# Forward pass with conditioning, selective scan, expert mixtures, LoRA, attention and adapters

A Trainium2 kernel in raw Bass, and a series of changes to it. Each change is traced through the code, then its result is given.

Each stage is a function of the batch index `b` that opens blocks with one program per engine, and semaphores order the engines. On the Vector engine a `Chain` counts finished steps, and `all_but(k)` waits for all but the last `k` of them. In the scan of `mixer` the Tensor engine spreads the B and C rows of each of 16 states into banks 4 to 7 of `ps`, the Scalar engine makes the decays `dA` and copies the C row to `cb`, and the Vector engine forms `ub` and scans it into `hs`. The product of `hs` and `cb` goes into `pr`, row 0 on the Vector engine (counted by `s_pd`) and rows 1 to 3 on GpSimd (counted by `s_pp`). The Tensor engine then sums `pr` over the states in banks 0 to 3, and the scan's working buffers have two slots chosen by `n % 2`.

## The inputs

The reference program's inputs, by name, type and shape:

~~~text
x: float32 [8, 512, 256]
condB_tauraws: float32 [8]
cond_256: float32 [8, 64]
condB_bn2: float32 [8]
cond_1024: float32 [8, 256]
itok_B_0_7: int32 [8]
itok_B_0_6: int32 [8]
L0_cond_tau_ctx: float32 []
L0_cond_Wg: float32 [256, 512]
L0_cond_bg: float32 [256]
L0_cond_Wn1: float32 [64, 256]
L0_cond_bn1: float32 [64]
L0_cond_Wsoma: float32 [256, 256]
L0_cond_bsoma: float32 [256]
L0_cond_Wtemp: float32 [256, 256]
L0_cond_btemp: float32 [256]
L0_cond_Wout: float32 [256, 256]
L0_cond_gamma: float32 [256]
L0_cond_beta: float32 [256]
L0_attn_W_in: float32 [1024, 256]
L0_attn_conv_w: float32 [512, 1, 4]
L0_attn_conv_b: float32 [512]
L0_attn_W_x: float32 [96, 512]
L0_attn_W_dt: float32 [512, 64]
L0_attn_b_dt: float32 [512]
L0_attn_A_raw: float32 [16, 512]
L0_attn_D: float32 [512]
L0_attn_W_out: float32 [256, 512]
L0_cond2_weight: float32 [8, 256, 256]
L0_cond2_bias: float32 [8, 256]
L0_ffn_Wg: float32 [256, 8]
L0_ffn_bg: float32 [8]
L0_ffn_W1: float32 [8, 256, 512]
L0_ffn_b1: float32 [8, 512]
L0_ffn_W2: float32 [8, 512, 256]
L0_ffn_b2: float32 [8, 256]
L1_cond_wi: float32 [1024, 256]
L1_cond_wo: float32 [256, 1024]
L1_cond_common_wi_a: float32 [16, 256]
L1_cond_common_wi_b: float32 [1024, 16]
L1_cond_common_wo_a: float32 [16, 1024]
L1_cond_common_wo_b: float32 [256, 16]
L1_cond_experts_wi_a: float32 [8, 16, 256]
L1_cond_experts_wi_b: float32 [8, 1024, 16]
L1_cond_experts_wo_a: float32 [8, 16, 1024]
L1_cond_experts_wo_b: float32 [8, 256, 16]
L1_attn_Wq: float32 [512, 256]
L1_attn_Wk: float32 [512, 256]
L1_attn_Wv: float32 [2048, 256]
L1_cond2_down_w: float32 [8, 256, 128]
L1_cond2_down_b: float32 [8, 128]
L1_cond2_up_w: float32 [8, 128, 256]
L1_cond2_up_b: float32 [8, 256]
L1_cond2_ln_g: float32 [8, 256]
L1_cond2_ln_b: float32 [8, 256]
L1_ffn_Wg: float32 [256, 32]
L1_ffn_W1: float32 [32, 256, 128]
L1_ffn_W2: float32 [32, 128, 256]
L1_ffn_W3: float32 [32, 256, 128]
L1_ffn_Ws1: float32 [256, 256]
L1_ffn_Ws2: float32 [256, 256]
L1_ffn_Ws3: float32 [256, 256]
~~~

## The kernel

This version passes the check below. Parts that the changes do not touch are left out, as marked.

~~~python
from contextlib import ExitStack
import numpy as np
import concourse.bass as bass
from concourse import mybir
F32 = mybir.dt.float32
BF16 = mybir.dt.bfloat16
I32 = mybir.dt.int32
ALU = mybir.AluOpType
ACT = mybir.ActivationFunctionType
X = mybir.AxisListType.X
P = 128
B = 8
T = 512
TT = T // P
D = 256
DC = D // P
NTR = 8
HN = 64
DI = 512
JI = DI // P
NS = 16
DTR = 64
E0, K0, H0 = 8, 2, 512
JH = H0 // P
FF = 1024
JF = FF // P
R = 16
NH, RH = 8, 64
E1, K1, H1 = 32, 4, 128
ES = 2
CAP = 4 * (B * T * K1) // E1
NW0, NW1 = 3, 6
EPS = 1e-5
GATE_EPS = 1e-9
TEMP = 5.0
class Chain:
    def __init__(self, eng, sem):
        self.eng, self.sem, self.n = eng, sem, 0
    def step(self, ins):
        ins.then_inc(self.sem, 1)
        self.n += 1
    def all_but(self, k):
        if self.n > k:
            self.eng.wait_ge(self.sem, self.n - k)
# ... lines 45 to 47 left out
def build(nc, a, out):
    with ExitStack() as ctx:
        def sb(name, shape, dt=F32, scope=ctx):
            return scope.enter_context(nc.sbuf_tensor(name, shape, dt))
        sems = []
        def sem(name):
            s = ctx.enter_context(nc.semaphore(name))
            sems.append(s)
            return s
        ps = ctx.enter_context(nc.psum_tensor("ps", [P, 8, 512], F32))
# ... lines 58 to 114 left out
        with nc.Block() as block:
            zeroed = ((Wn2, 0.0), (Wdt, 0.0), (Bi, 0.0), (Bo, 0.0), (b2p, 0.0), (h1, 0.0), (dts, 0.0),
                      (gT, 0.0), (low, 0.0), (carry, 0.0), (wgt, 1.0), (epst, EPS), (ones, 1.0), (mean, 1.0 / D))
            @block.gpsimd
            def _(pool):
                for t, v in zeroed:
                    pool.memset(t[:], v).then_inc(masks, 1)
                pool.memset(ident[:, :], 0.0).then_inc(masks, 1)
                pool.memset(tri[:, :], 1.0).then_inc(masks, 1)
                pool.memset(sel[:, :, :], 0.0).then_inc(masks, 1)
                n = len(zeroed) + 3
                pool.wait_ge(masks, n)
                pool.affine_select(out=ident[:, :], in_=ident[:, :], compare_op=ALU.not_equal, fill=1.0,
                                   base=0, pattern=[[-1, P]], channel_multiplier=1).then_inc(masks, 1)
                pool.affine_select(out=tri[:, :], in_=tri[:, :], compare_op=ALU.is_ge, fill=0.0,
                                   base=0, pattern=[[1, P]], channel_multiplier=-1).then_inc(masks, 1)
                n += 2
                for g in range(3):
                    pool.affine_select(out=sel[:, :, :], in_=sel[:, :, :], compare_op=ALU.not_equal, fill=1.0,
                                       base=-32 * g, pattern=[[-1, 2 * NS], [0, P]],
                                       channel_multiplier=1).then_inc(masks, 1)
                    n += 1
                    pool.wait_ge(masks, n)
            @block.sync
            def _(sp):
                for t, name in loads:
                    dst = t if isinstance(t, bass.AP) else t[:]
                    sp.dma_start(dst, a[name]).then_inc(ld, 16)
                sp.dma_start(tau[:, 0:NTR], a["tau"].partition_broadcast(P)).then_inc(ld, 16)
                sp.dma_start(tau[:, NTR:NTR + 1], a["tau_ctx"].partition_broadcast(P)).then_inc(ld, 16)
                sp.dma_start(bn2[:, :], a["bn2"].partition_broadcast(P)).then_inc(ld, 16)
                sp.dma_start(bg0[:, :], a["bg0"].partition_broadcast(P)).then_inc(ld, 16)
                sp.wait_ge(masks, len(zeroed))
                sp.dma_start(Wn2[0:HN, :], a["Wn2"]).then_inc(ld, 16)
                sp.dma_start(Wdt[0:DTR, :], a["Wdt"]).then_inc(ld, 16)
                sp.dma_start(Bi[0:R, :], a["Bic"]).then_inc(ld, 16)
                sp.dma_start(Bo[0:R, :], a["Boc"]).then_inc(ld, 16)
                sp.dma_start(b2p[0:E0, :], a["b2"]).then_inc(ld, 16)
                sp.wait_ge(ld, 16 * (len(loads) + 9))
            @block.scalar
            def _(act):
                act.wait_ge(ld, 16 * (len(loads) + 9))
                act.wait_ge(exps, 1)
                act.activation(alpha[:, :], tau[:, :], ACT.Exp).then_inc(exps, 1)
                act.activation(An[:, :, :], An[:, :, :], ACT.Exp).then_inc(exps, 1)
                act.wait_ge(exps, 4)
                act.activation(blend[:, :, :], blend[:, :, :], ACT.Exp).then_inc(exps, 1)
            @block.vector
            def _(dve):
# ... lines 164 to 166 left out
                for k in (1, 2):
                    ch.step(dve.tensor_copy(Wxbc[:, :, k, :], Wxbc[:, :, 0, :]))
                ch.step(dve.tensor_copy(Wn2r[:, :, :], Wn2[:, :].unsqueeze(2).to_broadcast([P, NTR, P])))
                ch.link(dve.tensor_reduce(bl1[:, :], WoutC[:, :, :], X, ALU.add))
                ch.link(dve.tensor_scalar(bl1[:, :], bl1[:, :], 1.0 / D, None, ALU.mult))
# ... lines 172 to 174 left out
                dve.wait_ge(exps, 3)
                dve.tensor_tensor(blend[:, :, :], blend[:, :, :], bl1[:, :].unsqueeze(2).to_broadcast([P, DC, NTR]),
                                  ALU.subtract).then_inc(exps, 1)
                ch.link(dve.tensor_scalar(alpha[:, :], alpha[:, :], 1.0, None, ALU.add))
# ... lines 179 to 183 left out
                ch.link(dve.tensor_tensor(blend[:, :, :], blend[:, :, :],
                                          bl1[:, :].unsqueeze(2).to_broadcast([P, DC, NTR]), ALU.mult))
        SETUP_SEMS = len(sems)
        c_in = sem("cond_x_loaded")
        c_ctx = sem("cond_context_ready")
        c_h1, c_soma, c_gate, c_mod, c_tg, c_out, c_var = (
            sem("cond_" + n) for n in ("hidden_product", "soma_product", "gate_product", "mod_product",
                                       "temporal_product", "out_product", "variance_product"))
        c_act = sem("cond_act_step")
        c_dve = sem("cond_dve_step")
        c_tempo = sem("cond_temporal_ready")
        c_sg = sem("cond_soma_gated")
        m_xz, m_dt, m_bc, m_dl = (sem("mix_" + n) for n in ("in_product", "dt_product", "bc_product", "delta_product"))
        m_act = sem("mix_act_step")
        m_dve = sem("mix_dve_step")
        m_conv = sem("mix_conv_ready")
        m_split = sem("mix_bc_split")
        s_b, s_c = sem("scan_b_spread"), sem("scan_c_spread")
        s_cc = sem("scan_c_copied")
        s_da = sem("scan_decay_ready")
        s_bm, s_h = sem("scan_input_ready"), sem("scan_state_ready")
        s_pd, s_pp = sem("scan_product_dve"), sem("scan_product_pool")
        s_acc = sem("scan_accumulated")
        s_y = sem("scan_y_ready")
        s_yd = sem("scan_y_step")
        s_o = sem("scan_out_product")
        f_id, f_w = sem("f_subject_loaded"), sem("f_subject_weights")
        f_e = [sem(f"f_expert_weights_{i}") for i in range(NW0)]
        f_y, f_ya = sem("f_y_product"), sem("f_y_ready")
        f_lg, f_st, f_ex, f_gt = sem("f_logits"), sem("f_gate_step"), sem("f_gate_exp"), sem("f_gates_turned")
        f_gc, f_b2, f_yi = sem("f_gates_copied"), sem("f_bias_product"), sem("f_sum_started")
        f_up, f_g, f_dn, f_acc, f_tr = (sem("f_" + n) for n in ("up", "gelu", "down", "accumulated", "turned"))
        l_w, l_lo, l_lc, l_h, l_r = (sem("l_" + n) for n in ("lora_loaded", "low_product", "low_copied", "hidden_product",
                                                             "hidden_relu"))
# ... lines 218 to 237 left out
        def choose(dve, act, ch, gate_exp, logits, probs, tmp, srt, small, E, K, scale):
            def wide(t):
                return t.unsqueeze(2).to_broadcast([P, TT, E])
            ch.link(dve.tensor_reduce(small[:, 0, :], logits, X, ALU.max))
            dve.tensor_tensor(probs, logits, wide(small[:, 0, :]), ALU.subtract).then_inc(gate_exp, 1)
# ... lines 243 to 246 left out
            for t in range(TT):
                ch.step(dve.max(srt[:, t, :], probs[:, t, :]))
            ch.all_but(0)
            kth = srt[:, :, K - 1:K].to_broadcast([P, TT, E])
            ch.link(dve.tensor_tensor(tmp[:, 0], probs, kth, ALU.is_gt))
            ch.link(dve.tensor_tensor(tmp[:, 1], probs, kth, ALU.is_equal))
            ch.link(dve.tensor_reduce(small[:, 2, :], tmp[:, 0], X, ALU.add))
            for t in range(TT):
                ch.step(dve.tensor_tensor_scan(tmp[:, 2, t, :], tmp[:, 1, t, :], tmp[:, 1, t, :], 0.0,
                                               ALU.add, ALU.max))
            ch.all_but(0)
        def conditioner(b):
            with ExitStack() as st:
# ... lines 260 to 262 left out
                gated = sb("gated", [P, DC, T], scope=st)
                mod = sb("mod", [P, NTR, T], scope=st)
                gm = sb("gm", [P, DC, T], scope=st)
                tr = sb("tr", [P, DC, T], scope=st)
# ... lines 267 to 272 left out
                MODB = [5, 6, 7, 0]
                with nc.Block() as block:
                    @block.sync
                    def _(sp):
                        sp.dma_start(x[:, :, :], a["x"][b]).then_inc(c_in, 16)
                    @block.tensor
                    def _(pe):
# ... lines 280 to 289 left out
                        pe.wait_ge(c_act, 1)
                        for d in range(NTR):
                            if d >= 4:
                                pe.wait_ge(c_act, 5 + d - 3)
# ... lines 294 to 299 left out
                        for j in range(DC):
                            product(pe, ps[:, 3 + j, :], [(WoutC[:, k, j * P:(j + 1) * P], sg[:, k, :])
                                                          for k in range(DC)], c_out)
                        pe.wait_ge(c_act, 5 + NTR + DC + DC)
                        product(pe, ps[:, 5, :], [(mean[:, :], sq[:, k, :]) for k in range(DC)], c_var)
                    @block.scalar
                    def _(act):
# ... lines 307 to 312 left out
                        for j in range(DC):
                            act.wait_ge(c_gate, j + 1)
                            act.activation(wg[:, j, :], ps[:, 3 + j, :], ACT.Sigmoid,
                                           bias=bg[:, j:j + 1]).then_inc(c_act, 1)
                        for d in range(NTR):
                            act.wait_ge(c_mod, d + 1)
                            act.activation(mod[:, d, :], ps[:, MODB[d % 4], :], ACT.Sigmoid,
# ... lines 320 to 330 left out
                    def _(dve):
                        ch = Chain(dve, c_dve)
                        dve.wait_ge(c_in, 16)
                        for j in range(DC):
                            dve.tensor_tensor_scan(cx[:, j, :], alpha[:, NTR:NTR + 1].to_broadcast([P, T]), x[:, j, :],
                                                   0.0, ALU.mult, ALU.add).then_inc(c_ctx, 1)
                        dve.wait_ge(c_act, 3 + DC)
                        for j in range(DC):
                            ch.step(dve.tensor_tensor(gated[:, j, :], x[:, j, :], wg[:, j, :], ALU.mult))
                        for d in range(NTR):
                            dve.wait_ge(c_act, 5 + d + 1)
                            for j in range(DC):
                                ch.all_but(1)
                                ch.step(dve.scalar_tensor_tensor(out=gm[:, j, :], in0=mod[:, d, :], scalar=0.5,
                                                                 in1=gated[:, j, :], op0=ALU.add, op1=ALU.mult))
                            for j in range(DC):
                                ch.all_but(1)
                                ch.step(dve.tensor_tensor_scan(tr[:, j, :], alpha[:, d:d + 1].to_broadcast([P, T]),
                                                               gm[:, j, :], 0.0, ALU.mult, ALU.add))
                            for j in range(DC):
                                ch.all_but(1 if d < NTR - 1 or j == 0 else 0)
                                if d == 0:
                                    ins = dve.tensor_scalar(tempo[:, j, :], tr[:, j, :], blend[:, j, d:d + 1], None,
                                                            ALU.mult)
                                else:
                                    ins = dve.scalar_tensor_tensor(out=tempo[:, j, :], in0=tr[:, j, :],
                                                                   scalar=blend[:, j, d:d + 1], in1=tempo[:, j, :],
                                                                   op0=ALU.mult, op1=ALU.add)
                                if d < NTR - 1:
                                    ch.step(ins)
                                else:
                                    ins.then_inc(c_tempo, 1)
                        for j in range(DC):
                            dve.wait_ge(c_act, 5 + NTR + j + 1)
                            dve.tensor_tensor(sg[:, j, :], soma[:, j, :], tg[:, j, :], ALU.mult).then_inc(c_sg, 1)
                        dve.wait_ge(c_act, 5 + NTR + 2 * DC + 1)
                        ch.link(dve.reciprocal(rstd[:, :], std[:, :]))
                        for j in range(DC):
                            ch.step(dve.scalar_tensor_tensor(out=y[:, j, :], in0=ps[:, 3 + j, :], scalar=gamma[:, j:j + 1],
                                                             in1=rstd[:, :], op0=ALU.mult, op1=ALU.mult))
                        for j in range(DC):
                            ch.all_but(1)
                            ch.step(dve.tensor_scalar(y[:, j, :], y[:, j, :], beta[:, j:j + 1], None, ALU.add))
        def mixer(b):
            with ExitStack() as st:
# ... lines 376 to 380 left out
                with ExitStack() as st1:
# ... lines 382 to 385 left out
                    with nc.Block() as block:
                        @block.tensor
                        def _(pe):
                            for j in range(2 * JI):
                                product(pe, ps[:, j, :], [(Win[:, k, j * P:(j + 1) * P], y[:, k, :]) for k in range(DC)],
                                        m_xz)
                            pe.wait_ge(m_act, 3 * JI)
                            product(pe, ps[0:DTR, 0, :], [(Wxd[:, k, :], xs[:, k, :]) for k in range(JI)], m_dt)
                            product(pe, ps[0:96, 1, :], [(Wxbc[:, k, :, :].rearrange("p a b -> p (a b)"), xs[:, k, :])
                                                         for k in range(JI)], m_bc)
                            pe.wait_ge(m_act, 3 * JI + 1)
                            for j in range(JI):
                                product(pe, ps[:, 2 + j, :], [(Wdt[:, j * P:(j + 1) * P], dts[:, :])], m_dl)
                        @block.scalar
                        def _(act):
                            for j in range(JI):
                                act.wait_ge(m_xz, j + 1)
                                act.activation(cv[:, j, :], ps[:, j, :], ACT.Identity, bias=convb[:, j:j + 1],
                                               scale=cw[:, j, 3:4]).then_inc(m_act, 1)
                            for j in range(JI):
                                act.wait_ge(m_xz, JI + j + 1)
                                act.activation(sz[:, j, :], ps[:, JI + j, :], ACT.Silu).then_inc(m_act, 1)
                            for j in range(JI):
                                act.wait_ge(m_conv, j + 1)
                                act.activation(xs[:, j, :], cv[:, j, :], ACT.Silu).then_inc(m_act, 1)
                            act.wait_ge(m_dt, 1)
                            act.activation(dts[0:DTR, :], ps[0:DTR, 0, :], ACT.Copy).then_inc(m_act, 1)
                            act.wait_ge(m_split, 2)
                            act.activation(ab[:, :, :], pre[:, :, :], ACT.Abs).then_inc(m_act, 1)
                            act.wait_ge(m_act, 3 * JI + 2)
                            act.activation(ab[:, :, :], ab[:, :, :], ACT.Exp, scale=-1.0).then_inc(m_act, 1)
                            act.wait_ge(m_act, 3 * JI + 3)
                            act.activation(ab[:, :, :], ab[:, :, :], ACT.Ln, bias=1.0).then_inc(m_act, 1)
                        @block.vector
                        def _(dve):
                            ch = Chain(dve, m_dve)
                            for j0 in range(0, JI, 2):
                                dve.wait_ge(m_act, j0 + 2)
                                for s in (1, 2, 3):
                                    for j in (j0, j0 + 1):
                                        ch.all_but(1 if s < 3 or j == j0 else 0)
                                        ins = dve.scalar_tensor_tensor(
                                            out=cv[:, j, s:T], in0=ps[:, j, 0:T - s], scalar=cw[:, j, 3 - s:4 - s],
                                            in1=cv[:, j, s:T], op0=ALU.mult, op1=ALU.add)
                                        if s < 3:
                                            ch.step(ins)
                                        else:
                                            ins.then_inc(m_conv, 1)
                            dve.wait_ge(m_bc, 1)
                            ch.link(dve.tensor_copy(bc[:, :], ps[0:96, 1, :]))
                            ch.link(dve.tensor_tensor(r1[0:96, :], ps[0:96, 1, :], bc[:, :], ALU.subtract))
                            ch.step(dve.tensor_copy(bc[32:64, :], r1[32:64, :]))
                            ch.link(dve.tensor_copy(bc[64:96, :], r1[64:96, :]))
                            ch.link(dve.tensor_tensor(r1[64:96, :], r1[64:96, :], bc[64:96, :], ALU.subtract))
                            dve.tensor_copy(bc[64:96, :], r1[64:96, :]).then_inc(m_split, 1)
                            for j in range(JI):
                                dve.wait_ge(m_dl, j + 1)
                                ins = dve.tensor_scalar(pre[:, j, :], ps[:, 2 + j, :], bdt[:, j:j + 1], None, ALU.add)
                                if j < JI - 1:
                                    ch.link(ins)
                                else:
                                    ins.then_inc(m_split, 1)
                            dve.wait_ge(m_act, 3 * JI + 4)
                            ch.link(dve.scalar_tensor_tensor(out=dl[:, :, :], in0=pre[:, :, :], scalar=0.0,
                                                             in1=ab[:, :, :], op0=ALU.max, op1=ALU.add))
                            ch.step(dve.tensor_tensor(u[:, :, :], dl[:, :, :], xs[:, :, :], ALU.mult))
                with ExitStack() as st2:
                    dA = sb("dA", [P, 2, JI, T], scope=st2)
                    ub = sb("ub", [P, 2, JI, T], scope=st2)
                    hs = sb("hs", [P, 2, JI, T], scope=st2)
                    pr = sb("pr", [P, 2, JI, T], scope=st2)
                    cb = sb("cb", [P, 2, T], scope=st2)
                    JD = 1
                    with nc.Block() as block:
                        @block.tensor
                        def _(pe):
                            def spread(n):
                                if n >= 2:
                                    pe.wait_ge(s_bm, n - 1)
                                pe.matmul(ps[:, 4 + n % 2, :], sel[:, n, :], bc[:, :], start=True,
                                          stop=True).then_inc(s_b, 1)
                                if n >= 2:
                                    pe.wait_ge(s_cc, n - 1)
                                pe.matmul(ps[:, 6 + n % 2, :], sel[:, NS + n, :], bc[:, :], start=True,
                                          stop=True).then_inc(s_c, 1)
                            def add_up(n):
                                pe.wait_ge(s_pd, n + 1)
                                for j in range(JI):
                                    if j == JD:
                                        pe.wait_ge(s_pp, n + 1)
                                    ins = pe.matmul(ps[:, j, :], ident[:, :], pr[:, n % 2, j, :],
                                                    start=(n == 0), stop=(n == NS - 1))
                                ins.then_inc(s_acc, 1)
                            spread(0)
                            spread(1)
                            for n in range(NS):
                                if n + 2 < NS:
                                    spread(n + 2)
                                add_up(n)
                            pe.wait_ge(s_y, JI)
                            for j in range(DC):
                                product(pe, ps[:, 4 + j, :], [(Wo[:, k, j * P:(j + 1) * P], u[:, k, :])
                                                              for k in range(JI)], s_o)
                        @block.scalar
                        def _(act):
                            for n in range(NS):
                                if n >= 2:
                                    act.wait_ge(s_h, n - 1)
                                for j in range(JI):
                                    act.activation(dA[:, n % 2, j, :], dl[:, j, :], ACT.Exp,
                                                   scale=An[:, j, n:n + 1]).then_inc(s_da, 1)
                                act.wait_ge(s_c, n + 1)
                                if n >= 2:
                                    act.wait_ge(s_pd, n - 1)
                                    act.wait_ge(s_pp, n - 1)
                                act.activation(cb[:, n % 2, :], ps[:, 6 + n % 2, :], ACT.Copy).then_inc(s_cc, 1)
                        @block.vector
                        def _(dve):
                            def into(n):
                                dve.wait_ge(s_b, n + 1)
                                if n >= 2:
                                    dve.wait_ge(s_h, n - 1)
                                dve.tensor_tensor(ub[:, n % 2], u[:, :, :],
                                                  ps[:, 4 + n % 2, :].unsqueeze(1).to_broadcast([P, JI, T]),
                                                  ALU.mult).then_inc(s_bm, 1)
                            def scan(n):
                                dve.wait_ge(s_da, JI * (n + 1))
                                dve.wait_ge(s_bm, n + 1)
                                if n >= 2:
                                    dve.wait_ge(s_pd, n - 1)
                                    dve.wait_ge(s_pp, n - 1)
                                for j in range(JI):
                                    ins = dve.tensor_tensor_scan(hs[:, n % 2, j, :], dA[:, n % 2, j, :],
                                                                 ub[:, n % 2, j, :], 0.0, ALU.mult, ALU.add)
                                ins.then_inc(s_h, 1)
                            def out(n):
                                dve.wait_ge(s_h, n + 1)
                                dve.wait_ge(s_cc, n + 1)
                                if n >= 2:
                                    dve.wait_ge(s_acc, n - 1)
                                dve.tensor_tensor(pr[:, n % 2, 0:JD, :], hs[:, n % 2, 0:JD, :],
                                                  cb[:, n % 2, :].unsqueeze(1).to_broadcast([P, JD, T]),
                                                  ALU.mult).then_inc(s_pd, 1)
                            into(0)
                            for n in range(NS):
                                if n + 1 < NS:
                                    into(n + 1)
                                scan(n)
                                if n >= 1:
                                    out(n - 1)
                            out(NS - 1)
                            dve.wait_ge(s_acc, NS)
                            ch = Chain(dve, s_yd)
                            for j in range(JI):
                                ch.step(dve.scalar_tensor_tensor(out=ub[:, 0, j, :], in0=xs[:, j, :],
                                                                 scalar=Dv[:, j:j + 1], in1=ps[:, j, :],
                                                                 op0=ALU.mult, op1=ALU.add))
                            dve.wait_ge(s_bm, NS)
                            for j in range(JI):
                                dve.wait_ge(s_yd, j + 1)
                                dve.tensor_tensor(u[:, j, :], ub[:, 0, j, :], sz[:, j, :], ALU.mult).then_inc(s_y, 1)
                            for j in range(DC):
                                dve.wait_ge(s_o, j + 1)
                                ch.step(dve.tensor_tensor(x[:, j, :], x[:, j, :], ps[:, 4 + j, :], ALU.add))
                        @block.gpsimd
                        def _(pool):
                            for n in range(NS):
                                pool.wait_ge(s_h, n + 1)
                                pool.wait_ge(s_cc, n + 1)
                                if n >= 2:
                                    pool.wait_ge(s_acc, n - 1)
                                pool.tensor_tensor(pr[:, n % 2, JD:JI, :], hs[:, n % 2, JD:JI, :],
                                                   cb[:, n % 2, :].unsqueeze(1).to_broadcast([P, JI - JD, T]),
                                                   ALU.mult).then_inc(s_pp, 1)
        def first_mixture(b):
            with ExitStack() as st:
                ws = sb("ws", [P, DC * D + DC], scope=st)
                we = sb("we", [P, NW0, DC * H0 + JH * D], scope=st)
                hid = sb("hid", [P, 2, JH, T], scope=st)
                acc = sb("acc", [P, TT, D], scope=st)
                lg = sb("lg", [P, TT, E0], scope=st)
                pb = sb("pb", [P, TT, E0], scope=st)
                tmp = sb("tmp", [P, 3, TT, E0], scope=st)
                srt = sb("srt", [P, TT, 8], scope=st)
                small = sb("small", [P, 4, TT], scope=st)
                gates = sb("gates", [P, TT, E0], scope=st)
                wsub = ws[:, 0:DC * D].rearrange("p (k m) -> p k m", k=DC)
                bsub = ws[:, DC * D:DC * D + DC]
                w1 = [we[:, i, 0:DC * H0].rearrange("p (k m) -> p k m", k=DC) for i in range(NW0)]
                w2 = [we[:, i, DC * H0:].rearrange("p (k m) -> p k m", k=JH) for i in range(NW0)]
                with nc.Block() as block:
                    @block.sync
                    def _(sp):
                        sp.dma_start(ids[0:1, 0:1], a["subject"][b]).then_inc(f_id, 16)
                        for e in range(NW0):
                            sp.dma_start(we[:, e, :], a["E0"][e]).then_inc(f_e[e % NW0], 16)
                        sp.wait_ge(f_id, 16)
                        subject = sp.value_load(ids[0:1, 0:1], min_val=0, max_val=7)
                        sp.dma_start(ws[:, :], a["Wsub"][subject]).then_inc(f_w, 16)
                        for e in range(NW0, E0):
                            sp.wait_ge(f_dn, TT * (e - NW0 + 1))
                            sp.dma_start(we[:, e % NW0, :], a["E0"][e]).then_inc(f_e[e % NW0], 16)
                    @block.tensor
                    def _(pe):
# ... lines 590 to 597 left out
                        def up(e):
                            pe.wait_ge(f_e[e % NW0], 16 * (e // NW0 + 1))
                            for j in range(JH):
                                if e:
                                    pe.wait_ge(f_g, JH * (e - 1) + j + 1)
                                product(pe, ps[:, j, :], [(w1[e % NW0][:, k, j * P:(j + 1) * P], y[:, k, :])
                                                          for k in range(DC)], f_up)
                        def down(e):
                            o = 4 + 2 * (e % 2)
                            pe.wait_ge(f_g, JH * (e + 1))
                            if e >= 2:
                                pe.wait_ge(f_acc, TT * (e - 1))
                            for t in range(TT):
                                product(pe, ps[:, o + t // 2, (t % 2) * D:(t % 2 + 1) * D],
                                        [(hid[:, e % 2, k, t * P:(t + 1) * P], w2[e % NW0][:, k, :])
                                         for k in range(JH)], f_dn)
                        up(0)
                        pe.wait_ge(f_ex, 3)
# ... lines 616 to 633 left out
                    def _(act):
# ... lines 635 to 639 left out
                        def gelu(e):
                            for j in range(JH):
                                act.wait_ge(f_up, JH * e + j + 1)
                                if e >= 2:
                                    act.wait_ge(f_dn, TT * (e - 1))
# ... lines 645 to 647 left out
                        act.wait_ge(f_gt, TT)
                        act.activation(gT[0:E0, :], ps[0:E0, 7, :], ACT.Copy).then_inc(f_gc, 1)
                        act.wait_ge(f_b2, TT)
                        act.activation(acc[:, :, :], ps[:, 4:6, :], ACT.Copy).then_inc(f_yi, 1)
                        for e in range(1, E0):
                            gelu(e)
# ... lines 654 to 690 left out
        def lora_feed_forward(b):
            with ExitStack() as st:
                hid = sb("lhid", [P, JF, T], scope=st)
                with nc.Block() as block:
                    @block.sync
                    def _(sp):
                        subject = sp.value_load(ids[0:1, 0:1], min_val=0, max_val=7)
                        sp.dma_start(Ai[:, :, R:2 * R], a["Aie"][subject]).then_inc(l_w, 16)
                        sp.dma_start(Bi[R:2 * R, :], a["Bie"][subject]).then_inc(l_w, 16)
                        sp.dma_start(Ao[:, :, R:2 * R], a["Aoe"][subject]).then_inc(l_w, 16)
                        sp.dma_start(Bo[R:2 * R, :], a["Boe"][subject]).then_inc(l_w, 16)
                    @block.tensor
                    def _(pe):
                        pe.wait_ge(l_w, 64)
                        product(pe, ps[0:2 * R, 0, :], [(Ai[:, k, :], x[:, k, :]) for k in range(DC)], l_lo)
                        pe.wait_ge(l_lc, 1)
                        for f in range(JF):
                            if f == 7:
                                pe.wait_ge(l_r, 1)
                            product(pe, ps[:, 1 + f % 7, :],
                                    [(wi[:, k, f * P:(f + 1) * P], x[:, k, :]) for k in range(DC)]
                                    + [(Bi[:, f * P:(f + 1) * P], low[:, 0, :])], l_h)
                        pe.wait_ge(l_r, JF)
                        product(pe, ps[0:2 * R, 0, :], [(Ao[:, k, :], hid[:, k, :]) for k in range(JF)], l_lo)
                        pe.wait_ge(l_lc, 2)
                        for j in range(DC):
                            product(pe, ps[:, 2 + j, :],
                                    [(wo[:, k, j * P:(j + 1) * P], hid[:, k, :]) for k in range(JF)]
                                    + [(Bo[:, j * P:(j + 1) * P], low[:, 1, :])], l_o)
                    @block.scalar
                    def _(act):
                        act.wait_ge(l_lo, 1)
                        act.activation(low[0:2 * R, 0, :], ps[0:2 * R, 0, :], ACT.Copy, scale=2.0).then_inc(l_lc, 1)
                        for f in range(JF):
                            act.wait_ge(l_h, f + 1)
                            act.activation(hid[:, f, :], ps[:, 1 + f % 7, :], ACT.Relu).then_inc(l_r, 1)
                        act.wait_ge(l_lo, 2)
                        act.activation(low[0:2 * R, 1, :], ps[0:2 * R, 0, :], ACT.Copy, scale=2.0).then_inc(l_lc, 1)
                        for j in range(DC):
                            act.wait_ge(l_o, j + 1)
                            act.activation(y[:, j, :], ps[:, 2 + j, :], ACT.Copy).then_inc(l_oc, 1)
        def attention(b):
            with ExitStack() as st:
# ... lines 734 to 737 left out
                V = sb("V", [P, TT, NH * D], scope=st)
                with ExitStack() as st1:
                    Wv = sb("Wv", [P, DC, NH * D], scope=st1)
                    with nc.Block() as block:
                        @block.sync
                        def _(sp):
                            sp.dma_start(Wq[:, :, :], a["Wq"]).then_inc(a_pj, 16)
                            sp.dma_start(Wk[:, :, :], a["Wk"]).then_inc(a_s, 16)
                            sp.dma_start(Wv[:, :, :], a["Wv"]).then_inc(a_pv, 16)
                        @block.gpsimd
                        def _(pool):
                            for h in range(NH):
                                o = RH * (1 - h % 2)
                                pool.memset(Qz[o:o + RH, h, :], 0.0).then_inc(a_mx, 1)
                        @block.tensor
                        def _(pe):
# ... lines 754 to 775 left out
                        def _(act):
                            for h in range(NH):
                                o = RH * (h % 2)
                                act.wait_ge(a_tp, h // 2 + 1)
                                act.activation(Qz[o:o + RH, h, :], ps[o:o + RH, h // 2, :], ACT.Copy).then_inc(a_ea, 1)
                            for i in range(0, 4 * TT, 2):
                                t, n = i // 4, i % 4
                                act.wait_ge(a_tp, NH + i + 1)
                                act.activation(V[:, t, n * 512:(n + 1) * 512], ps[:, i % 8, :], ACT.Copy).then_inc(a_ea, 1)
                        @block.vector
                        def _(dve):
                            for j in range(NH // 2):
                                dve.wait_ge(a_tp, NH // 2 + j + 1)
                                dve.tensor_copy(Kt[:, j, :], ps[:, 4 + j, :]).then_inc(a_ev, 1)
                            for i in range(1, 4 * TT, 2):
                                t, n = i // 4, i % 4
                                dve.wait_ge(a_tp, NH + i + 1)
                                dve.tensor_copy(V[:, t, n * 512:(n + 1) * 512], ps[:, i % 8, :]).then_inc(a_ev, 1)
                with ExitStack() as st2:
# ... lines 795 to 800 left out
                    with nc.Block() as block:
                        @block.tensor
                        def _(pe):
# ... lines 804 to 808 left out
                            def turn(h, m):
                                i = TT * h + m
                                pe.wait_ge(p_nm, TT * (h + 1))
                                if i >= 2:
                                    pe.wait_ge(p_ta if m % 2 == 0 else p_td, (i - 2) // 2 + 1)
                                for t in range(TT):
                                    ins = pe.transpose(ps[:, 4 + m % 2, t * P:(t + 1) * P],
# ... lines 816 to 838 left out
                        def _(act):
                            def exps(h):
                                act.wait_ge(p_mx, h + 1)
                                if h >= 2:
                                    act.wait_ge(p_tp, TT * (h - 1))
                                for t in range(TT):
                                    act.activation(pp[:, h % 2, t, :], ps[:, t, :], ACT.Exp, bias=nm[:, h % 2, t:t + 1],
                                                   accum_out=sm[:, h % 2, t:t + 1]).then_inc(p_ex, 1)
                            exps(0)
                            for h in range(NH):
                                if h + 1 < NH:
                                    exps(h + 1)
                                for m in (0, 2):
                                    act.wait_ge(p_tp, TT * h + m + 1)
                                    if h >= 2:
                                        act.wait_ge(p_pv, h - 1)
                                    act.activation(pT[:, h % 2, m, :], ps[:, 4, :], ACT.Copy).then_inc(p_ta, 1)
                        @block.vector
                        def _(dve):
# ... lines 858 to 903 left out
                    def _(sp):
                        sp.dma_start(ids[0:1, 1:2], a["profile"][b]).then_inc(d_id, 16)
                        sp.wait_ge(d_id, 16)
                        profile = sp.value_load(ids[0:1, 1:2], min_val=0, max_val=7)
                        sp.dma_start(wa[:, :], a["Wad"][profile]).then_inc(d_w, 16)
                    @block.tensor
                    def _(pe):
                        pe.wait_ge(d_w, 16)
                        product(pe, ps[:, 0, :], [(down[:, k, :], x[:, k, :]) for k in range(DC)], d_z)
                        pe.wait_ge(d_za, 1)
                        for j in range(DC):
                            product(pe, ps[:, 1 + j, :], [(up[:, j * P:(j + 1) * P], z[:, :])], d_u)
                        pe.wait_ge(d_y, DC)
                        product(pe, ps[:, 3, :], [(mean[:, :], yy[:, k, :]) for k in range(DC)], d_mn)
                        pe.wait_ge(d_sq, DC)
                        product(pe, ps[:, 4, :], [(mean[:, :], sq[:, k, :]) for k in range(DC)], d_var)
                    @block.scalar
                    def _(act):
                        act.wait_ge(d_z, 1)
                        act.activation(z[:, :], ps[:, 0, :], ACT.Relu, bias=bd).then_inc(d_za, 1)
                        for j in range(DC):
                            act.wait_ge(d_yc, j + 1)
                            act.activation(sq[:, j, :], yc[:, j, :], ACT.Square).then_inc(d_sq, 1)
                        act.wait_ge(d_var, 1)
                        act.activation(sd[:, :], ps[:, 4, :], ACT.Sqrt, bias=epst[:, :]).then_inc(d_sd, 1)
# ... lines 929 to 948 left out
        def second_mixture(b):
            with ExitStack() as st:
                NE = E1 + ES
# ... lines 952 to 962 left out
                with nc.Block() as block:
                    @block.sync
                    def _(sp):
                        for e in range(NE):
                            if e >= NW1:
                                sp.wait_ge(g_dn, TT * (e - NW1 + 1))
                            sp.dma_start(we[:, e % NW1, :], a["E1"][e]).then_inc(g_e[e % NW1], 16)
                        sp.wait_ge(g_o, DC)
                        sp.dma_start(out[b], x[:, :, :]).then_inc(g_out, 16)
                        sp.wait_ge(g_out, 16)
# ... lines 973 to 1011 left out
                    def _(act):
                        act.wait_ge(g_ex, 1)
                        act.activation(pb[:, :, :], pb[:, :, :], ACT.Exp).then_inc(g_ex, 1)
                        for e in range(NE):
                            act.wait_ge(g_up, 2 * e + 1)
                            if e >= 2:
                                act.wait_ge(g_hh, e - 1)
                            act.activation(si[:, e % 2, :], ps[:, 2 * (e % 2), :], ACT.Silu).then_inc(g_si, 1)
# ... lines 1020 to 1077 left out
                def _(sp):
                    for s in sems[SETUP_SEMS:]:
                        sp.sem_clear(s)
# ... lines 1081 to 1083 left out
def cols(v):
    return np.asarray(v).reshape(-1, P).T
# ... lines 1086 to 1124 left out
def kernel(**inputs):
# ... lines 1126 to 1129 left out
    aps = {k[3:]: nc.dram_tensor(k, v.shape, mybir.dt.from_np(v.dtype), kind="ExternalInput").ap()
           for k, v in arrays.items()}
    out = nc.dram_tensor("out", (B, P, DC, T), F32, kind="ExternalOutput").ap()
# ... lines 1133 to 1137 left out
~~~

## The check

Each version is built for the chip and then run in the instruction-level simulator with its race detector on. The run must end, and the outputs must be finite and agree with the reference within bounds. A version can fail by a data race (a PSUM bank conflict among them), a semaphore race, a deadlock, NaN or inf, wrong values, a read of memory that it has not written, or a refusal by the build. The simulator fills memory that was never written with NaN and refuses most reads of bytes that still belong to an earlier tile.

## Change 1, to the kernel above

~~~diff
--- before.py
+++ after.py
@@ -199,10 +199,9 @@
         m_conv = sem("mix_conv_ready")
         m_split = sem("mix_bc_split")
         s_b, s_c = sem("scan_b_spread"), sem("scan_c_spread")
-        s_cc = sem("scan_c_copied")
         s_da = sem("scan_decay_ready")
         s_bm, s_h = sem("scan_input_ready"), sem("scan_state_ready")
-        s_pd, s_pp = sem("scan_product_dve"), sem("scan_product_pool")
+        s_pd = sem("scan_product_ready")
         s_acc = sem("scan_accumulated")
         s_y = sem("scan_y_ready")
         s_yd = sem("scan_y_step")
@@ -454,33 +453,32 @@
                     ub = sb("ub", [P, 2, JI, T], scope=st2)
                     hs = sb("hs", [P, 2, JI, T], scope=st2)
                     pr = sb("pr", [P, 2, JI, T], scope=st2)
-                    cb = sb("cb", [P, 2, T], scope=st2)
-                    JD = 1
                     with nc.Block() as block:
                         @block.tensor
                         def _(pe):
-                            def spread(n):
+                            def spread_b(n):
                                 if n >= 2:
                                     pe.wait_ge(s_bm, n - 1)
                                 pe.matmul(ps[:, 4 + n % 2, :], sel[:, n, :], bc[:, :], start=True,
                                           stop=True).then_inc(s_b, 1)
+                            def spread_c(n):
                                 if n >= 2:
-                                    pe.wait_ge(s_cc, n - 1)
+                                    pe.wait_ge(s_pd, n - 1)
                                 pe.matmul(ps[:, 6 + n % 2, :], sel[:, NS + n, :], bc[:, :], start=True,
                                           stop=True).then_inc(s_c, 1)
                             def add_up(n):
                                 pe.wait_ge(s_pd, n + 1)
                                 for j in range(JI):
-                                    if j == JD:
-                                        pe.wait_ge(s_pp, n + 1)
                                     ins = pe.matmul(ps[:, j, :], ident[:, :], pr[:, n % 2, j, :],
                                                     start=(n == 0), stop=(n == NS - 1))
                                 ins.then_inc(s_acc, 1)
-                            spread(0)
-                            spread(1)
+                            for n in range(2):
+                                spread_b(n)
+                                spread_c(n)
                             for n in range(NS):
                                 if n + 2 < NS:
-                                    spread(n + 2)
+                                    spread_b(n + 2)
+                                    spread_c(n + 2)
                                 add_up(n)
                             pe.wait_ge(s_y, JI)
                             for j in range(DC):
@@ -494,11 +492,6 @@
                                 for j in range(JI):
                                     act.activation(dA[:, n % 2, j, :], dl[:, j, :], ACT.Exp,
                                                    scale=An[:, j, n:n + 1]).then_inc(s_da, 1)
-                                act.wait_ge(s_c, n + 1)
-                                if n >= 2:
-                                    act.wait_ge(s_pd, n - 1)
-                                    act.wait_ge(s_pp, n - 1)
-                                act.activation(cb[:, n % 2, :], ps[:, 6 + n % 2, :], ACT.Copy).then_inc(s_cc, 1)
                         @block.vector
                         def _(dve):
                             def into(n):
@@ -513,18 +506,17 @@
                                 dve.wait_ge(s_bm, n + 1)
                                 if n >= 2:
                                     dve.wait_ge(s_pd, n - 1)
-                                    dve.wait_ge(s_pp, n - 1)
                                 for j in range(JI):
                                     ins = dve.tensor_tensor_scan(hs[:, n % 2, j, :], dA[:, n % 2, j, :],
                                                                  ub[:, n % 2, j, :], 0.0, ALU.mult, ALU.add)
                                 ins.then_inc(s_h, 1)
                             def out(n):
                                 dve.wait_ge(s_h, n + 1)
-                                dve.wait_ge(s_cc, n + 1)
+                                dve.wait_ge(s_c, n + 1)
                                 if n >= 2:
                                     dve.wait_ge(s_acc, n - 1)
-                                dve.tensor_tensor(pr[:, n % 2, 0:JD, :], hs[:, n % 2, 0:JD, :],
-                                                  cb[:, n % 2, :].unsqueeze(1).to_broadcast([P, JD, T]),
+                                dve.tensor_tensor(pr[:, n % 2], hs[:, n % 2],
+                                                  ps[:, 6 + n % 2, :].unsqueeze(1).to_broadcast([P, JI, T]),
                                                   ALU.mult).then_inc(s_pd, 1)
                             into(0)
                             for n in range(NS):
@@ -547,16 +539,6 @@
                             for j in range(DC):
                                 dve.wait_ge(s_o, j + 1)
                                 ch.step(dve.tensor_tensor(x[:, j, :], x[:, j, :], ps[:, 4 + j, :], ALU.add))
-                        @block.gpsimd
-                        def _(pool):
-                            for n in range(NS):
-                                pool.wait_ge(s_h, n + 1)
-                                pool.wait_ge(s_cc, n + 1)
-                                if n >= 2:
-                                    pool.wait_ge(s_acc, n - 1)
-                                pool.tensor_tensor(pr[:, n % 2, JD:JI, :], hs[:, n % 2, JD:JI, :],
-                                                   cb[:, n % 2, :].unsqueeze(1).to_broadcast([P, JI - JD, T]),
-                                                   ALU.mult).then_inc(s_pp, 1)
         def first_mixture(b):
             with ExitStack() as st:
                 ws = sb("ws", [P, DC * D + DC], scope=st)
~~~

The scan's C product moves wholly to the Vector engine, which reads the spread row from PSUM, so `cb`, `s_cc`, `s_pp` and the GpSimd block go away. Two things are to be checked: whether `spread_c` rewrites a bank of `ps` only after `out` has read it, and whether the waits on `s_b`, `s_c`, `s_pd` and `s_acc` can all be met in each engine's issue order.

`spread_c(n)` writes bank `6 + n % 2`, and its only reader is now `out(n)`. For `n >= 2` the line `pe.wait_ge(s_pd, n - 1)` stands before the matmul. Each `out` adds one to `s_pd`, so n - 1 means that `out(n - 2)`, the previous reader of that bank, is complete. The other way, `out(n)` has `dve.wait_ge(s_c, n + 1)`, which only the finished matmul of `spread_c(n)` meets. The two engines therefore never hold bank 6 or 7 together.

In pass n the Vector engine issues `into(n + 1)`, `scan(n)`, `out(n - 1)`. `into(n + 1)` needs `spread_b(n + 1)`, which PE issues behind `spread_c(n)` and `add_up(n - 2)`; both need `out(n - 2)`, issued one pass earlier. `scan(n)` needs that same `out(n - 2)`. `out(n - 1)` needs `spread_c(n - 1)` and `add_up(n - 3)`, and neither needs a product later than `out(n - 3)`. The decays for n wait on `scan(n - 2)`.

`s_b`, `s_c`, `s_pd` and `s_acc` each receive 16 increments, and the largest wait on each is 16. Every wait points to earlier work, so no circle closes.

Verdict: it passes the check.

Result: the version passed the check.

## Change 2, to the kernel above

~~~diff
--- before.py
+++ after.py
@@ -348,7 +348,7 @@
                                 ch.step(dve.tensor_tensor_scan(tr[:, j, :], alpha[:, d:d + 1].to_broadcast([P, T]),
                                                                gm[:, j, :], 0.0, ALU.mult, ALU.add))
                             for j in range(DC):
-                                ch.all_but(1 if d < NTR - 1 or j == 0 else 0)
+                                ch.all_but(1)
                                 if d == 0:
                                     ins = dve.tensor_scalar(tempo[:, j, :], tr[:, j, :], blend[:, j, d:d + 1], None,
                                                             ALU.mult)
@@ -423,7 +423,7 @@
                                 dve.wait_ge(m_act, j0 + 2)
                                 for s in (1, 2, 3):
                                     for j in (j0, j0 + 1):
-                                        ch.all_but(1 if s < 3 or j == j0 else 0)
+                                        ch.all_but(1)
                                         ins = dve.scalar_tensor_tensor(
                                             out=cv[:, j, s:T], in0=ps[:, j, 0:T - s], scalar=cw[:, j, 3 - s:4 - s],
                                             in1=cv[:, j, s:T], op0=ALU.mult, op1=ALU.add)
@@ -559,8 +559,9 @@
                                                    ALU.mult).then_inc(s_pp, 1)
         def first_mixture(b):
             with ExitStack() as st:
+                NW = 3
                 ws = sb("ws", [P, DC * D + DC], scope=st)
-                we = sb("we", [P, NW0, DC * H0 + JH * D], scope=st)
+                we = sb("we", [P, NW, DC * H0 + JH * D], scope=st)
                 hid = sb("hid", [P, 2, JH, T], scope=st)
                 acc = sb("acc", [P, TT, D], scope=st)
                 lg = sb("lg", [P, TT, E0], scope=st)
~~~

The final steps of the `tempo` sum and of the convolution now wait with `ch.all_but(1)` throughout, and `we` is sized by a local `NW`. Two things are to be checked: whether the last `tempo` step for `j = 1` starts after the scan into `tr[:, 1, :]` completes, and whether the `s == 3` step for `j0 + 1` starts after the `s == 2` write of that row of `cv`.

`gated` takes 2 steps of `ch`, and each of the passes `d = 0` to `d = 6` takes 6, which makes 44. In pass 7 the two `gm` steps are 45 and 46, and the scans into `tr[:, 0, :]` and `tr[:, 1, :]` are 47 and 48. The `tempo` step for `j = 0` waits for 47, which covers its row. It increments `c_tempo`, so `ch.n` stays 48. `ch.all_but(1)` for `j = 1` again waits for 47, and that step reads `tr[:, 1, :]`, written by step 48. No semaphore orders the two.

The convolution holds a second fault. With `j0 = 0`, the `s == 2` write for `j = 1` is step 4, and the `s == 3` step waits for 3. It comes later, since `mixer` adds to the `x` that `conditioner` loads. `NW` equals `NW0`, so `we` is unchanged.

The Trainium skill, page "VectorE: DVE Perf Modes", says one intervening Vector op removed the stale reads it measured. The `j = 0` step intervenes here, so by that measurement a chip is not harmed, but the race detector's rule is broken.

Verdict: it fails with a data race.

Result: the version failed with a data race.

~~~text
RaceCondition: Single-core race (core 0)
READ(tr) without proper synchronization with prior op WRITE(tr) which is DVE instruction #66, but this READ is only synchronized with DVE instructions through #65.
Prior Instruction I-388 : DVE TensorScalarPtr wait:S[cond_dve_step]>=46 out=[dt.float32@tr_set+512:[[1024, 128], [1, 512]]] in=[dt.float32@alpha_set+7:[[9, 128], [0, 512]], 0, dt.float32@gm_set+512:[[1024, 128], [1, 512]]] op0=AluOpType.mult reverse0=False op1=AluOpType.add reverse1=False apply_transpose=False is_tensor_scalar_addr=False is_scalar_tensor_tensor=True is_tensor_tensor_scan=True negate_second_output=False  update:S[cond_dve_step]++1
[cut]
~~~

## Change 3, to the kernel above

~~~diff
--- before.py
+++ after.py
@@ -513,7 +513,6 @@
                                 dve.wait_ge(s_bm, n + 1)
                                 if n >= 2:
                                     dve.wait_ge(s_pd, n - 1)
-                                    dve.wait_ge(s_pp, n - 1)
                                 for j in range(JI):
                                     ins = dve.tensor_tensor_scan(hs[:, n % 2, j, :], dA[:, n % 2, j, :],
                                                                  ub[:, n % 2, j, :], 0.0, ALU.mult, ALU.add)
~~~

The Vector engine's `scan` no longer waits on `s_pp` before it writes a slot of `hs`. Two things are to be checked: whether GpSimd's read of `hs[:, n % 2, JD:JI, :]` is complete before `scan(n)` overwrites that slot on passes that begin with `into(n + 1)`, and whether the same holds for `scan(NS - 1)`.

`scan(n)` overwrites slot `n % 2` of `hs`, whose rows 1 to 3 GpSimd read for state n - 2; that read is complete when `s_pp` reaches n - 1. On a pass that begins with `into(n + 1)`, the Vector engine first waits for `s_b` at n + 2, the matmul of `spread(n + 1)`. PE issues it after `add_up(n - 2)`, which has `pe.wait_ge(s_pp, n + 1)` with its own index, hence n - 1. PE matmuls start in program order, so for n from 2 to 14 the read is complete before the scan.

`scan(15)` has no `into(16)` before it. It writes slot 1, last read by GpSimd for state 13, which needs `s_pp` at 14. The last `into` is `into(15)`; it reaches back through `add_up(12)` to 13. The wait `s_da` at 64 reaches the decays for state 15, which the Scalar engine issues after its copy for state 14, and that copy waited for `s_pp` at 13. `s_pd` at 14 counts only Vector products. `out(13)` waited for `s_acc` at 12, which is `add_up(11)`.

Row 0 is read by the Vector engine alone, so the scan into row 1 is the first write that can overtake GpSimd's read.

Verdict: it fails with a data race.

Result: the version failed with a data race.

~~~text
RaceCondition: Single-core race (core 0)
WRITE(hs) without proper synchronization with prior op READ(hs) which is Pool instruction #42, but this WRITE is only synchronized with Pool instructions through #41.
Prior Instruction I-1155 :  PL TensorTensor wait:S[scan_accumulated]>=12 out=[dt.float32@pr_set+2560:[[4096, 128], [1, 1536]]] in=[dt.float32@hs_set+2560:[[4096, 128], [1, 1536]], dt.float32@cb_set+512:[[1024, 128], [0, 3], [1, 512]]] op=AluOpType.mult  update:S[scan_product_pool]++1
[cut]
~~~
